# A change to a kernel

A Trainium2 kernel in Tile for eight cores. Each change is traced through the code before it is run; then its result is given, and at the end why.

## The inputs

From the reference program:

~~~python
kernel_name = 'mk_decoder_preln_d1_seqx_r4_a1b0ee'
~~~

The reference program's inputs, by name, type and shape, before any split over the cores:

~~~text
x: bfloat16 [4, 1024, 256]
ctx_1024: bfloat16 [4, 64, 256]
L0_attn_W_in: bfloat16 [256, 1024]
L0_attn_dw_kernel: bfloat16 [4, 512]
L0_attn_pw_kernel: bfloat16 [512, 512]
L0_attn_conv_bias: bfloat16 [512]
L0_attn_W_x: bfloat16 [512, 32]
L0_attn_W_dt: bfloat16 [16, 512]
L0_attn_b_dt: bfloat16 [512]
L0_attn_A_log: bfloat16 [512, 8]
L0_attn_D: bfloat16 [512]
L0_attn_W_out: bfloat16 [512, 256]
L0_xattn_Wq: bfloat16 [256, 1024]
L0_xattn_Wk: bfloat16 [256, 1024]
L0_xattn_Wv: bfloat16 [256, 1024]
L0_xattn_Wo: bfloat16 [1024, 256]
L0_xattn_bo: bfloat16 [256]
L0_ffn_wr: bfloat16 [256, 8]
L0_ffn_br: bfloat16 [8]
L0_ffn_w1: bfloat16 [8, 256, 1024]
L0_ffn_b1: bfloat16 [8, 1024]
L0_ffn_w2: bfloat16 [8, 1024, 256]
L0_ffn_b2: bfloat16 [8, 256]
~~~

## The kernel

This version passes the check below. Parts that the changes do not touch are left out, as marked.

~~~python
import concourse.bass as bass
from concourse import mybir
from concourse.libnrt import (
    PhysicalAddress,
    get_dma_mask_from_physical,
    logical_to_physical_core_id,
)
dt = mybir.dt
AF = mybir.ActivationFunctionType
OP = mybir.AluOpType
AX = mybir.AxisListType
ENG = mybir.EngineType
f32, f32r, bf16, f16, i32, u32 = dt.float32, dt.float32r, dt.bfloat16, dt.float16, dt.int32, dt.uint32
NARM = 512
NE = 8
NS = 704
NO = 3
BLK = [(0, 512), (512, 256), (768, 256)]
ROW0 = [0, 2, 3]
NB = len(BLK)
def input_shard_spec():
    b = ("core_a", "core_b")
# ... lines 23 to 32 left out
    }
def route(arm, src, dst):
    node = arm.node_id_4
    base = (arm.logical - arm.logical % 8) % 128
    ph = logical_to_physical_core_id(base + dst, node)
    me = logical_to_physical_core_id(base + src, node)
    mask = get_dma_mask_from_physical(me, ph)
    pa = PhysicalAddress.from_phys(ph, node_id=node)
    return dict(pid=pa.pnc, routing_id=pa.rid, dma_engine_mask=mask), bin(mask).count("1")
def kernel(tc, ins, outs):
# ... lines 43 to 47 left out
    ):
        xp_own = X.tile([32, 2, 512], f32, name="xp_own", offset=57344)
        xp_peer = X.tile([32, 2, 512], f32, name="xp_peer", offset=61440)
        yx = [K.tile([128, 4, ln // 2], f32r, name=f"yx{i}") for i, (_, ln) in enumerate(BLK)]
        gat = [nc.dram_tensor(f"gat_dram{i}", [8, 128, 256], bf16, kind="Internal") for i in range(4)]
        fin = K.tile([128, 4, 256], bf16, name="fin")
# ... lines 54 to 59 left out
def body(tc, nc, ins, out, K, X, cc, xp_own, xp_peer, yx, gat, fin):
    V, S, G, T, D = nc.vector, nc.scalar, nc.gpsimd, nc.tensor, nc.sync
    x, ctx = ins["x"], ins["ctx_1024"]
    Win, dw, pw = ins["L0_attn_W_in"], ins["L0_attn_dw_kernel"], ins["L0_attn_pw_kernel"]
    xb = X.tile([128, 8, 256], bf16, name="xb", offset=0)
    xv = x[0].rearrange("(t p) d -> p t d", p=128)
    winx = X.tile([128, 2, 512], bf16, name="winx", offset=4096)
    pwb = X.tile([128, 4, 256], bf16, name="pwb", offset=6144)
    dwr = X.tile([4, 512], bf16, name="dwr", offset=51200)
# ... lines 69 to 73 left out
    wxb = X.tile([128, 2, 32], bf16, name="wxb", offset=49408)
# ... lines 75 to 77 left out
    wzb = X.tile([128, 2, 256], bf16, name="wzb", offset=48128)
    D.dma_start(wzb[:], Win[:, bass.ds(half * 256 + 512, 256)].rearrange("(c p) e -> p c e", p=128))
    wdtb = X.tile([16, 256], bf16, name="wdtb", offset=50688)
    D.dma_start(wdtb[:], ins["L0_attn_W_dt"][:, :])
    vecb = K.tile([128, 3, 2], bf16, name="vecb")
    for i, n in enumerate(("L0_attn_conv_bias", "L0_attn_b_dt", "L0_attn_D")):
        D.dma_start(vecb[:, i, :], ins[n].rearrange("(c p) -> p c", p=128))
    alb = K.tile([128, 2, 8], bf16, name="alb")
    D.dma_start(alb[:], ins["L0_attn_A_log"].rearrange("(c p) n -> p c n", p=128))
    idf = K.tile([128, 128], f32, name="idf")
    G.memset(idf[:], 0.0)
    G.affine_select(out=idf[:], in_=idf[:], pattern=[[-1, 128]], compare_op=OP.not_equal, fill=1.0, base=0, channel_multiplier=1)
    idb = K.tile([128, 128], bf16, name="idb")
    S.copy(idb[:], idf[:])
    idr = K.tile([128, 128], f32r, name="idr")
    S.copy(idr[:], idf[:])
    onesr = K.tile([1, 128], bf16, name="onesr")
    V.memset(onesr[:], 1.0)
    epsb = K.tile([128, 1], f32, name="epsb")
    V.memset(epsb[:], 1e-5)
    zeros = K.tile([128, 512], bf16, name="zeros")
    V.memset(zeros[:], 0.0)
    mhalf = K.tile([128, 1], f32, name="mhalf")
    V.memset(mhalf[:], -0.5)
    xres = K.tile([128, 4, 256], bf16, name="xres")
    x2 = K.tile([128, 4, 256], f32, name="x2")
    l3b = K.tile([128, 4, 256], bf16, name="l3b")
    lg = K.tile([128, 4, 8], f32, name="lg")
    w1 = [None] * NE
    w2 = [None] * NE
    ENGS = {ENG.Activation, ENG.PE, ENG.DVE, ENG.Pool}
# ... lines 109 to 115 left out
    ):
        def sc_tile(shape, dtype=f32):
            return PC.tile(shape, dtype, name="pc", tag="pc")
        def pb_tile(shape, dtype=f32):
            return PD.tile(shape, dtype, name="pb", tag="pb")
        def pq_tile(shape, dtype=f32):
            return PM.tile(shape, dtype, name="mm", tag="mm")
        def py_tile(m, shape, dtype=f32):
            return PY.tile(shape, dtype, name=f"py{m}", tag=f"py{m}")
        turn = [0]
        def mm_tile(shape, dtype=f32):
            turn[0] += 1
            k = turn[0] % 8
            if k in (0, 2, 4):
                return pb_tile(shape, dtype)
            if k in (1, 5):
                return pq_tile(shape, dtype)
            if k == 3:
                return sc_tile(shape, dtype)
            return py_tile(0 if k == 6 else 1, shape, dtype)
        KT = X.tile([128, 8, 128], f32r, name="KT", offset=77824)
        VT = X.tile([128, 8, 128], bf16, name="VT", offset=81920)
        uT = X.tile([128, 2, 1027], f32r, name="uT", offset=28672)
        Pk = X.tile([128, 4, 4, 256], f32r, name="Pk", offset=12288)
        winT = X.tile([128, 4, 256], f32r, name="winT", offset=8192)
        Gw = X.tile([128, 2, 4, 256], f32r, name="Gw", offset=37888)
        xc, sz, delta = (
            [X.tile([128, 2, 512], dtype, name=f"{nm}{tb}", offset=o + 12288 * tb) for tb in range(2)]
            for nm, dtype, o in (("xc", f32r, 98304), ("sz", f32, 102400), ("delta", f32, 106496))
        )
        dwf = K.tile([128, 4, 4], f32, name="dwf")
        wx = X.tile([128, 2, 32], f32r, name="wx", offset=49152)
        wz = X.tile([128, 2, 256], f32r, name="wz", offset=46080)
        wdt = X.tile([16, 256], f32r, name="wdt", offset=49664)
        vec = C.tile([128, 3, 2], f32, name="vec")
        An = C.tile([128, 2, 8], f32, name="An")
        dD = C.tile([128, 2, 128], f32r, name="dD")
        bts = C.tile([128, 2, 4, 8], f32, name="bts")
        xds = C.tile([128, 2, 512], f32r, name="xds")
        hlast = C.tile([128, 2, 8, 1], f32, name="hlast")
        def pk(c, k, e):
            if e == "v":
                V.tensor_scalar(Pk[:, c, k, :], pwb[:, c, :], dwf[:, c, k : k + 1], None, op0=OP.mult)
            elif e == "s":
                S.activation(Pk[:, c, k, :], pwb[:, c, :], AF.Copy, scale=dwf[:, c, k : k + 1])
            else:
                G.tensor_scalar(Pk[:, c, k, :], pwb[:, c, :], dwf[:, c, k : k + 1], None, op0=OP.mult)
        us = {}
        def ln_rows(tb):
            st = R.tile([128, 4, 6], f32, name="st")
            mv = R.tile([128, 4, 2], f32, name="mv")
            for t in range(4):
                V.bn_stats(st[:, t, :], xb[:, tb * 4 + t, :])
                V.bn_aggr(mv[:, t, :], st[:, t, :])
            rs = R.tile([128, 4], f32, name="rs")
            S.activation(rs[:], mv[:, :, 1], AF.Sqrt, bias=epsb[:], scale=1.0)
            V.reciprocal(rs[:], rs[:])
            u = us[tb] = X.tile([128, 4, 256], f32r, name="u", bufs=2, offset=52224)
            for t in range(4):
                V.tensor_scalar(u[:, t, :], xb[:, tb * 4 + t, :], mv[:, t, 0:1], rs[:, t : t + 1], op0=OP.subtract, op1=OP.mult)
        def ln_T0(tb):
            for c in range(2):
                pt = mm_tile([128, 512])
                for t in range(4):
                    T.matmul(pt[:, t * 128 : (t + 1) * 128], us[tb][:, t, c * 128 : (c + 1) * 128], idr[:], start=True, stop=True)
                (S.copy if c else V.tensor_copy)(uT[:, c, 3 + tb * 512 : 3 + tb * 512 + 512], pt[:])
        def conv(tb, m):
            pc = mm_tile([128, 512])
            i = 0
            for c in range(2):
                for k in range(4):
                    T.matmul(pc[:], Gw[:, c, k, m * 128 : (m + 1) * 128], uT[:, c, tb * 512 + k : tb * 512 + k + 512], start=i == 0, stop=i == 7)
                    i += 1
            S.activation(xc[tb][:, m, :], pc[:], AF.Silu, bias=vec[:, 0, m : m + 1])
        def xdbl(tb):
            px = mm_tile([32, 512])
            for c in range(2):
                T.matmul(px[:], wx[:, c, :], xc[tb][:, c, :], start=c == 0, stop=c == 1)
            V.tensor_copy(xp_own[:, tb, :], px[:])
            for arm in tc.SwitchCoreId([ENG.Pool], n=NARM):
                r = arm.logical % 8
                to, n = route(arm, r, r ^ 1)
                cc.remote_dma(xp_peer[:, tb, :], xp_own[:, tb, :], remote_sem=cc.sems[tb], **to)
            cc.wait_inc(cc.sems[tb], n, acquire=[xp_peer[:, tb, :]])
        def zgate(tb, m):
            pz = mm_tile([128, 512])
            for c in range(2):
                T.matmul(pz[:], wz[:, c, m * 128 : (m + 1) * 128], uT[:, c, 3 + tb * 512 : 3 + tb * 512 + 512], start=c == 0, stop=c == 1)
            S.activation(sz[tb][:, m, :], pz[:], AF.Silu)
        def softplus(tb):
            V.tensor_add(xds[0:32, tb, :], xp_own[:, tb, :], xp_peer[:, tb, :])
            for m in range(2):
                pd = mm_tile([128, 512])
                T.matmul(pd[:], wdt[:, m * 128 : (m + 1) * 128], xds[0:16, tb, :], start=True, stop=True)
                S.activation(delta[tb][:, m, :], pd[:], AF.Softplus, bias=vec[:, 1, m : m + 1])
            pbt = mm_tile([128, 4, 8])
            for t in range(4):
                T.matmul(pbt[:, t, :], xds[:, tb, t * 128 : (t + 1) * 128], idr[:, 16:24], start=True, stop=True)
            V.tensor_copy(bts[:, tb], pbt[:])
        steps = [(b, n, m) for b in range(NB) for n in range(8) for m in range(2)]
        NK = len(steps)
        dus = {}
        bd, cbc, pbs, dAs, hs, hcs, pys, duT = {}, {}, {}, {}, {}, {}, {}, {}
        def span(b):
            t0, ln = BLK[b]
            return (t0 // 512, slice(t0 % 512, t0 % 512 + ln)), ln, ln // 128
        def do_du(b):
            (tb, ts), ln, _ = span(b)
            dus[b] = X.tile([128, 2, 512], f32r, name="du", offset=30720)
            duT[b] = X.tile([128, 4, 256], f32r, name="duT", bufs=2, offset=34816)
            for m in range(2):
                V.tensor_mul(dus[b][:, m, :ln], delta[tb][:, m, ts], xc[tb][:, m, ts].bitcast(f32))
        def do_du_T(b):
            du = dus[b]
            for t2 in range(BLK[b][1] // 256):
                pt = pq_tile([128, 512])
                for t in range(2):
                    for m in range(2):
                        o = (t2 * 2 + t) * 128
                        T.matmul(pt[:, (t * 2 + m) * 128 : (t * 2 + m + 1) * 128], du[:, m, o : o + 128], idr[:], start=True, stop=True)
                (V.tensor_copy if b == 0 and t2 else S.copy)(duT[b][:, t2 * 2 : t2 * 2 + 2, :], pt[:])
        def bcol(b, n):
            t0, ln = BLK[b]
            tb, q = divmod(t0 // 128, 4)
            return bts[:, tb, q : q + ln // 128, n : n + 1]
        def do_bd(b, n, eng):
            nt = span(b)[2]
            d = bd[b, n] = X.tile([128, 4, 128], f32r, name="bd", bufs=3, offset=0)
            if eng is S:
                for t in range(nt):
                    S.activation(d[:, t, :], idf[:], AF.Copy, scale=bcol(b, n)[:, t, :])
                return
            eng.tensor_tensor(
                d[:, :nt, :],
                idf[:].unsqueeze(1).to_broadcast([128, nt, 128]),
                bcol(b, n).to_broadcast([128, nt, 128]),
                op=OP.mult,
            )
        def do_cbc(b, n):
            t0, ln = BLK[b]
            pc = sc_tile([128, 512])
            T.matmul(pc[:, :ln], idr[:, 24 + n : 25 + n].to_broadcast([128, 128]), xds[:, t0 // 512, t0 % 512 : t0 % 512 + ln], start=True, stop=True)
            c = cbc[b, n] = X.tile([128, 512], f32, name="cbc", bufs=3, offset=43008)
            S.copy(c[:, :ln], pc[:, :ln])
        def do_dbu(k):
            b, n, m = steps[k]
            pb = pbs[k] = pb_tile([128, 512])
            for t in range(span(b)[2]):
                T.matmul(pb[:, t * 128 : (t + 1) * 128], duT[b][:, t, m * 128 : (m + 1) * 128], bd[b, n][:, t, :], start=True, stop=True)
        def do_dA(k):
            b, n, m = steps[k]
            (tb, ts), ln, _ = span(b)
            dA = dAs[k] = X.tile([128, 512], f32, name="dA", bufs=4, offset=6144)
            S.activation(dA[:, :ln], delta[tb][:, m, ts], AF.Exp, scale=An[:, m, n : n + 1])
        def do_scan(k):
            b, n, m = steps[k]
            ln = BLK[b][1]
            h = hs[k] = X.tile([128, 512], f32, name="h", bufs=4, offset=14336)
            init = 0.0 if b == 0 else hlast[:, m, n, :]
            V.tensor_tensor_scan(h[:, :ln], dAs[k][:, :ln], pbs[k][:, :ln], init, op0=OP.mult, op1=OP.add)
        def do_hc(k, eng):
            b, n, m = steps[k]
            ln = BLK[b][1]
            hc = hcs[k] = X.tile([128, 512], f32r, name="hc", bufs=4, offset=22528)
            eng.tensor_tensor(hc[:, :ln], hs[k][:, :ln], cbc[b, n][:, :ln], op=OP.mult)
            if b < NB - 1:
                eng.tensor_copy(hlast[:, m, n, :], hs[k][:, ln - 1 : ln])
        def do_acc(k):
            b, n, m = steps[k]
            ln = BLK[b][1]
            if n == 0:
                pys[b, m] = py_tile(m, [128, 512])
            T.matmul(pys[b, m][:, :ln], idr[:], hcs[k][:, :ln], start=n == 0, stop=False)
            T.matmul(pys[b, m][:, :ln], zeros[:, 0:128], zeros[:, :ln], start=False, stop=False)
        def finish(b, m):
# ... lines 291 to 293 left out
            yg = R.tile([128, 512], f32r, name="yg")
# ... lines 295 to 303 left out
            if m == 1:
                cc.wait_inc(cc.sems[6 + b], 2 * (n1 + n2), acquire=[yx[b][:]], expected_ns=3500)
        with tc.manual_schedule(engines=ENGS):
            G.memset(uT[:, :, 0:3].bitcast(f32), 0.0)
# ... lines 308 to 365 left out
        ctxb = K.tile([64, 256], bf16, name="ctxb")
        D.dma_start(ctxb[:], ctx[0])
        wkb = X.tile([128, 2, 1024], bf16, name="wkb", offset=65536)
        D.dma_start(wkb[:], ins["L0_xattn_Wk"].rearrange("(c p) e -> p c e", p=128))
        wqb = X.tile([128, 2, 1024], bf16, name="wqb", offset=69632)
        D.dma_start(wqb[:], ins["L0_xattn_Wq"].rearrange("(c p) e -> p c e", p=128))
        wvb = X.tile([128, 2, 1024], bf16, name="wvb", offset=73728)
        D.dma_start(wvb[:], ins["L0_xattn_Wv"].rearrange("(c p) e -> p c e", p=128))
        wob = X.tile([128, 8, 256], bf16, name="wob", offset=92160)
        D.dma_start(wob[:], ins["L0_xattn_Wo"].rearrange("(c p) e -> p c e", p=128))
        wo2b = X.tile([128, 4, 256], bf16, name="wo2b", offset=96256)
        D.dma_start(wo2b[:], ins["L0_attn_W_out"].rearrange("(c p) e -> p c e", p=128))
        for b, (t0, ln) in enumerate(BLK):
# ... lines 379 to 382 left out
        bob = K.tile([1, 256], bf16, name="bob")
        D.dma_start(bob[:], ins["L0_xattn_bo"].rearrange("(o e) -> o e", o=1))
        wrb = K.tile([128, 2, 8], bf16, name="wrb")
        D.dma_start(wrb[:], ins["L0_ffn_wr"].rearrange("(c p) e -> p c e", p=128))
        brb = K.tile([1, 8], bf16, name="brb")
        D.dma_start(brb[:], ins["L0_ffn_br"].rearrange("(o e) -> o e", o=1))
        b1b = K.tile([128, 1024], bf16, name="b1b")
        G.memset(b1b[:], 0.0)
        D.dma_start(b1b[0:8, :], ins["L0_ffn_b1"][:, :])
        b2b = K.tile([8, 256], bf16, name="b2b")
        D.dma_start(b2b[:], ins["L0_ffn_b2"][:, :])
        def load_w1(e):
            w1[e] = X.tile([128, 2, 1024], bf16, name=f"w1_{e}", offset=49152 + 4096 * e)
            D.dma_start(w1[e][:], ins["L0_ffn_w1"][e].rearrange("(c p) f -> p c f", p=128))
        def load_w2(e):
            w2[e] = X.tile([128, 8, 256], bf16, name=f"w2_{e}", offset=81920 + 4096 * e if e < 7 else 122880)
            D.dma_start(w2[e][:], ins["L0_ffn_w2"][e].rearrange("(k p) d -> p k d", p=128))
        for e in range(4):
            load_w1(e)
        wout = K.tile([128, 4, 256], f32r, name="wout")
        Mq = K.tile([128, 2, 1024], f32r, name="Mq")
        VW = K.tile([128, 8, 256], bf16, name="VW")
        wrr = K.tile([128, 2, 8], f32r, name="wrr")
        cT = K.tile([128, 2, 64], bf16, name="cT")
        def prep_attn():
            wqT = X.tile([128, 8, 256], f32r, name="wqT", offset=83968)
            pt = pq_tile([128, 2, 64], bf16)
            for c in range(2):
                T.transpose(pt[:, c, :], ctxb[:, c * 128 : (c + 1) * 128], idb[0:64, 0:64])
            yield
            S.copy(cT[:], pt[:])
            todo = []
            def kv(w, dst):
                pk = pq_tile([128, 8, 64])
                for j in range(8):
                    for c in range(2):
                        T.matmul(pk[:, j, :], w[:, c, j * 128 : (j + 1) * 128], cT[:, c, :], start=c == 0, stop=c == 1)
                def evac():
                    S.copy(dst[0:64, :, 0:64], pk[0:64])
                    S.copy(dst[64:128, :, 64:128], pk[64:128])
                return evac
            def qt(j2):
                pq = pq_tile([128, 2, 256], bf16)
                for j in range(2):
                    for c in range(2):
                        jj = j2 * 2 + j
                        T.transpose(pq[:, j, c * 128 : (c + 1) * 128], wqb[:, c, jj * 128 : (jj + 1) * 128], idb[:])
                return lambda: S.mul(wqT[:, j2 * 2 : j2 * 2 + 2, :], pq[:], 0.125)
            def mq(c, j2):
                pm = pq_tile([128, 512])
                for j in range(4):
                    jj = j2 * 4 + j
                    T.matmul(pm[:, j * 128 : (j + 1) * 128], wqT[:, jj, c * 128 : (c + 1) * 128], KT[:, jj, :], start=True, stop=True)
                return lambda: S.copy(Mq[:, c, j2 * 512 : (j2 + 1) * 512], pm[:])
            def vw(j2):
                pv = pq_tile([128, 2, 256])
                for j in range(2):
                    T.matmul(pv[:, j, :], VT[:, j2 * 2 + j, :], wob[:, j2 * 2 + j, :], start=True, stop=True)
                return lambda: S.copy(VW[:, j2 * 2 : j2 * 2 + 2, :], pv[:])
            work = [lambda j=j: qt(j) for j in range(2)] + [lambda: kv(wkb, KT), lambda: kv(wvb, VT)]
            work += [lambda j=j: qt(j) for j in range(2, 4)]
            work += [lambda j=j, c=c: mq(c, j) for j in range(2) for c in range(2)] + [lambda j=j: vw(j) for j in range(4)]
            last = None
            for w in work:
                nxt = w()
                if last:
                    last()
                last = nxt
                yield
            last()
            S.copy(wout[:], wo2b[:])
            S.copy(wrr[:], wrb[:])
            yield
        def rstd(src, mv, rs, st, tail):
            V.bn_stats(st[:], src)
            V.bn_aggr(mv[:], st[:])
            if tail:
                V.tensor_scalar(rs[:], mv[:, 1:2], 1e-5, None, op0=OP.add)
                G.tensor_tensor(rs[:], rs[:], mhalf[:], op=OP.pow)
                return
            S.activation(rs[:], mv[:, 1:2], AF.Ln, bias=epsb[:], scale=1.0)
            S.activation(rs[:], rs[:], AF.Exp, scale=-0.5)
        def post(tb, tk, tile):
            i = ROW0[tb] + tk
            p1 = tile([128, 256])
            for c in range(4):
                T.matmul(p1[:], yx[tb][:, c, tk * 128 : (tk + 1) * 128], wout[:, c, :], start=c == 0, stop=c == 3)
            yield
            x1 = R.tile([128, 256], f32, name="x1")
            adds[i] = V.tensor_add(x1[:], p1[:], xres[:, i, :])
            st = R.tile([128, 6], f32, name="st2")
            mv = R.tile([128, 2], f32, name="mv2")
            rs = R.tile([128, 1], f32, name="rs2")
            rstd(x1[:], mv, rs, st, tb == NB - 1)
            yield
            l2 = R.tile([128, 256], f32r, name="l2")
            V.tensor_scalar(l2[:], x1[:], mv[:, 0:1], rs[:], op0=OP.subtract, op1=OP.mult)
            pt = tile([128, 2, 128])
            for c in range(2):
                T.matmul(pt[:, c, :], l2[:, c * 128 : (c + 1) * 128], idr[:], start=True, stop=True)
            lT = R.tile([128, 2, 128], f32r, name="l2T")
            S.copy(lT[:], pt[:])
            yield
            ex = R.tile([128, 16, 64], bf16, name="ex")
            mx = R.tile([128, 16], f32, name="mx")
            su = R.tile([128, 16], f32, name="su")
            sub = R.tile([128, 16], bf16, name="sub")
            for hf in range(2):
                hh = slice(hf * 8, hf * 8 + 8)
                ps = tile([128, 8, 64])
                for c in range(2):
                    T.matmul(ps[:], lT[:, c, :], Mq[:, c, hf * 512 : (hf + 1) * 512], start=c == 0, stop=c == 1)
                yield
                V.tensor_reduce(mx[:, hh], ps[:], axis=AX.X, op=OP.max)
                sm = R.tile([128, 8, 64], f32, name="sm")
                V.tensor_tensor(sm[:], ps[:], mx[:, hh].unsqueeze(2).to_broadcast([128, 8, 64]), op=OP.subtract)
                S.activation(ex[:, hh, :], sm[:], AF.Exp)
            yield
            pa = tile([128, 8, 128], bf16)
            aT = R.tile([128, 8, 128], bf16, name="aT")
            for hf in range(2):
                hh = slice(hf * 8, hf * 8 + 8)
                V.tensor_reduce(su[:, hh], ex[:, hh, :], axis=AX.X, op=OP.add)
                with nc.allow_low_precision("softmax weights are bf16"):
                    V.reciprocal(sub[:, hh], su[:, hh])
                V.tensor_tensor(ex[:, hh, :], ex[:, hh, :], sub[:, hh].unsqueeze(2).to_broadcast([128, 8, 64]), op=OP.mult)
# ... lines 509 to 513 left out
            for j in range(8):
                T.matmul(po[:], aT[:, j, :], VW[:, j, :], start=j == 0, stop=False)
            T.matmul(po[:], onesr[:], bob[:], start=False, stop=True)
            yield
            V.tensor_add(x2[:, i, :], po[:], x1[:])
            rstd(x2[:, i, :], mv, rs, st, tb == NB - 1)
            yield
            l3 = R.tile([128, 256], f32r, name="l3")
            V.tensor_scalar(l3[:], x2[:, i, :], mv[:, 0:1], rs[:], op0=OP.subtract, op1=OP.mult)
            pt = tile([128, 2, 128])
            for c in range(2):
                T.matmul(pt[:, c, :], l3[:, c * 128 : (c + 1) * 128], idr[:], start=True, stop=True)
            l3T = R.tile([128, 2, 128], f32r, name="l3T")
            S.copy(l3T[:], pt[:])
            S.copy(l3b[:, i, :], l3[:].bitcast(f32))
            yield
            pr = tile([128, 8])
            for c in range(2):
# ... lines 532 to 535 left out
        adds = {}
        fill = []
        def filler():
            while fill:
                try:
                    next(fill[0])
                    return
                except StopIteration:
                    fill.pop(0)
        def both(gens):
            gens = list(gens)
            while gens:
                for g in list(gens):
                    try:
                        next(g)
                    except StopIteration:
                        gens.remove(g)
                        continue
                    yield
        if True:
            fill.append(prep_attn())
            do_cbc(0, 0)
            do_du_T(0)
# ... lines 559 to 561 left out
            for k in range(NK + 2):
                if k < NK:
                    b, n, m = steps[k]
                    if m == 0 and k + 4 < NK:
                        b4, n4, _ = steps[k + 4]
                        do_bd(b4, n4, G)
                    if m == 0 and k + 2 < NK:
                        b2, n2, _ = steps[k + 2]
                        do_cbc(b2, n2)
# ... lines 571 to 578 left out
                if k >= 2:
                    do_acc(k - 2)
                    pb_, pn, pm_ = steps[k - 2]
                    if pn == 7:
                        finish(pb_, pm_)
                        if pm_ == 1 and pb_ == 0:
                            for e in range(4, 8):
                                load_w2(e)
                        if pm_ == 1 and pb_ < NB - 1:
                            fill.append(both([post(pb_, t, pq_tile) for t in range(BLK[pb_][1] // 256)]))
                if k == 15:
                    while fill:
                        filler()
                    for e in range(4):
# ... lines 593 to 595 left out
                if k >= 19:
                    filler()
            while fill:
                filler()
        moe_k = moe_consts(nc, K, b1b, idb, pq_tile)
        M = Moe(tc, nc, ins, K, X, C, cc, idr, idb, lg, l3b, x2, b2b, b1b, w1, w2, fin, gat, moe_k)
        turn = [0, 0]
        def a_tile(shape, dtype=f32):
            turn[0] += 1
            return sc_tile(shape, dtype) if turn[0] % 4 == 0 else pb_tile(shape, dtype)
        def c_tile(shape, dtype=f32):
            turn[1] += 1
            k = turn[1] % 4
            return pq_tile(shape, dtype) if k % 2 == 0 else py_tile(k // 2, shape, dtype)
        p2 = post(2, 0, a_tile)
        r0 = M.route(0, c_tile)
        for _ in range(3):
            next(r0)
        next(p2)
        next(p2)
        M.after = adds[3]
        for g in (p2, r0, M.route(1, a_tile), M.dispatch(0, c_tile), M.dispatch(1, a_tile), M.ffn(0, c_tile), M.ffn(1, a_tile)):
            for _ in g:
                pass
    for arm in tc.SwitchCoreId([ENG.SP], n=NARM):
        if arm.logical % 8 == 0:
            for blk, (t0, ln) in enumerate(BLK):
                for k in range(ln // 256):
                    D.dma_start(
                        out[:, t0 : t0 + ln, :].rearrange("b (h k p) d -> k b h (p d)", h=2, p=128)[k],
                        gat[ROW0[blk] + k][:, :, :].rearrange("(b h) p d -> b h (p d)", b=4),
                    )
def moe_consts(nc, C, b1b, idb, tile):
    V, G, T = nc.vector, nc.gpsimd, nc.tensor
    io = C.tile([128, NS], f16, name="io")
    G.iota(io[:], pattern=[[1, NS]], base=0, channel_multiplier=0, allow_small_or_imprecise_dtypes=True)
    io8 = C.tile([128, 8], f32, name="io8")
    G.iota(io8[:], pattern=[[1, 8]], base=0, channel_multiplier=0, allow_small_or_imprecise_dtypes=True)
    e64 = C.tile([128, 8], f32, name="e64")
    G.iota(e64[:], pattern=[[64, 8]], base=0, channel_multiplier=0, allow_small_or_imprecise_dtypes=True)
    iop = C.tile([128, 6], f32, name="iop")
    G.iota(iop[:], pattern=[[128, 6]], base=0, channel_multiplier=1, allow_small_or_imprecise_dtypes=True)
    ltri = C.tile([128, 128], bf16, name="ltri")
    G.memset(ltri[:], 1.0)
    G.affine_select(out=ltri[:], in_=ltri[:], pattern=[[1, 128]], compare_op=OP.is_gt, fill=0.0, base=0, channel_multiplier=-1)
    onesm = C.tile([128, 128], bf16, name="onesm")
    G.memset(onesm[:], 1.0)
    lim = C.tile([128, 8, NO], f32, name="lim")
    G.iota(lim[:], pattern=[[0, 8], [64, NO]], base=64, channel_multiplier=0, allow_small_or_imprecise_dtypes=True)
    esel = C.tile([128, 8, 64], bf16, name="esel")
    G.memset(esel[:], 1.0)
    G.affine_select(out=esel[:], in_=esel[:], pattern=[[1, 8], [0, 64]], compare_op=OP.is_equal, fill=0.0, base=0, channel_multiplier=-1)
    b1T = C.tile([128, 64], f32, name="b1T")
    pt = tile([128, 8, 8], bf16)
    for f in range(8):
        T.transpose(pt[:, f, :], b1b[0:8, f * 128 : (f + 1) * 128], idb[0:8, 0:8])
    nc.scalar.copy(b1T[:].rearrange("p (e f) -> p f e", e=8), pt[:])
    return io, io8, e64, iop, ltri, onesm, lim, esel, b1T
class Moe:
    def __init__(self, tc, nc, ins, K, X, C, cc, idr, idb, lg, l3b, x2, b2b, b1b, w1, w2, fin, gat, consts):
        self.__dict__.update(locals())
        self.b1T = consts[8]
        self.pos, self.tei, self.esel, self.wo1, self.wo2, self.PT, self.ohT, self.xs = {}, {}, {}, {}, {}, {}, {}, {}
    def route(self, tb, tile):
        nc, C, X = self.nc, self.C, self.X
        V, S, G, T, D = nc.vector, nc.scalar, nc.gpsimd, nc.tensor, nc.sync
        io, io8, e64, iop, ltri, onesm, lim, _, _ = self.consts
        t = lambda shape, dtype, name: C.tile(shape, dtype, name=f"{name}_{tb}")
        ix = t([128, 2, 8], u32, "ix8")
        mx = t([128, 2, 8], f32, "mx8")
# ... lines 666 to 702 left out
        te = t([128, NO, 8], f32, "te")
        V.tensor_tensor(te[:], incl[:].unsqueeze(1).to_broadcast([128, NO, 8]), io8[:, 0:NO].unsqueeze(2).to_broadcast([128, NO, 8]), op=OP.is_le)
        tef = t([128, NO], f32, "tef")
        V.tensor_reduce(tef[:], te[:], axis=AX.X, op=OP.add)
        V.tensor_scalar(tef[:], tef[:], 7.0, None, op0=OP.min)
        tei = self.tei[tb] = t([1, NO], i32, "tei")
        V.tensor_copy(tei[:], tef[0:1, :])
        es = self.esel[tb] = t([128, NO, 64], bf16, "es")
        V.tensor_tensor(es[:], tef[:].unsqueeze(2).to_broadcast([128, NO, 64]), iop[:, 0:1].unsqueeze(2).to_broadcast([128, NO, 64]), op=OP.is_equal)
        self.wo1[tb], self.wo2[tb] = [], []
        for o in range(NO):
            e = D.value_load(tei[0:1, o : o + 1], min_val=0, max_val=7)
            a = X.tile([128, 2, 1024], bf16, name=f"wo1_{o}", offset=4096 * o)
            da = D.dma_start(a[:], self.ins["L0_ffn_w1"][bass.ds(e, 1)].rearrange("o (c p) f -> p (o c) f", p=128))
            b = X.tile([128, 8, 256], bf16, name=f"wo2_{o}", offset=110592 + 4096 * o)
            db = D.dma_start(b[:], self.ins["L0_ffn_w2"][bass.ds(e, 1)].rearrange("o (k p) d -> p (o k) d", p=128))
            if tb == 0:
                for d in (da, db):
                    self.tc.add_manual_dep(
                        d.ins,
                        self.after.ins.name,
                        mybir.DependencyInfo(mybir.DependencyClass.Sync, mybir.DependencyReason.DATA),
                        reason="leave the queues to the exchange of the last block",
                    )
            self.wo1[tb].append(a)
            self.wo2[tb].append(b)
        yield
    def dispatch(self, tb, tile):
        nc, C, X = self.nc, self.C, self.X
        V, S, G, T, D = nc.vector, nc.scalar, nc.gpsimd, nc.tensor, nc.sync
        io, _, _, iop, _, _, _, _, _ = self.consts
        pos = self.pos[tb]
        P = X.tile([128, 2, NS], bf16, name=f"P{tb}", offset=16384 + 22528 * tb)
        for i in range(2):
            V.tensor_scalar(P[:, i, :], io[:], pos[:, i : i + 1], None, op0=OP.is_equal)
        xs = self.xs[tb] = X.tile([128, 2, NS], bf16, name=f"xs{tb}", offset=19200 + 2816 * tb)
        for n0, n1 in ((0, 512), (512, NS)):
            for d in range(2):
                pm = tile([128, n1 - n0])
                for i in range(2):
                    T.matmul(pm[:], self.l3b[:, tb * 2 + i, d * 128 : (d + 1) * 128], P[:, i, n0:n1], start=i == 0, stop=i == 1)
                (V.tensor_copy if d else S.copy)(xs[:, d, n0:n1], pm[:])
            yield
        posr = X.tile([128, 2, 128], f32r, name=f"posr{tb}", offset=41728 + 1024 * tb)
        V.tensor_copy(posr[:], pos[:].unsqueeze(2).to_broadcast([128, 2, 128]))
        pp = tile([128, 2, 128])
        for i in range(2):
            T.matmul(pp[:, i, :], posr[:, i, :], self.idr[:], start=True, stop=True)
        posb = X.tile([128, 256], f16, name=f"posb{tb}", offset=43776 + 512 * tb)
        S.copy(posb[:], pp[:].rearrange("p i t -> p (i t)"))
        PT = self.PT[tb] = X.tile([128, 6, 256], bf16, name=f"PT{tb}", offset=24832 + 3072 * tb)
        for j in range(6):
            V.tensor_scalar(PT[:, j, :], posb[:], iop[:, j : j + 1], None, op0=OP.is_equal)
        yield
    def ffn(self, tb, tile):
        nc, C, X, cc, tc = self.nc, self.C, self.X, self.cc, self.tc
        V, S, G, T, D = nc.vector, nc.scalar, nc.gpsimd, nc.tensor, nc.sync
        esel = self.consts[7]
        xs = self.xs[tb]
        ys = X.tile([128, 6, 256], bf16, name="ys", offset=30976)
        hg = {}
        def up(t):
            if t < NE:
                wa, sel = self.w1[t], esel[:, t, :]
            else:
                wa, sel = self.wo1[tb][t - NE], self.esel[tb][:, t - NE, :]
            ph = tile([128, 8, 64])
            for f in range(8):
                if tb == 0:
                    T.matmul(ph[:, f, :], self.b1b[:, f * 128 : (f + 1) * 128], sel, start=True, stop=False)
                for c in range(2):
                    T.matmul(ph[:, f, :], wa[:, c, f * 128 : (f + 1) * 128], xs[:, c, t * 64 : (t + 1) * 64], start=tb == 1 and c == 0, stop=c == 1)
            g = hg[t] = X.tile([128, 8, 64], bf16, name="hg", bufs=4, offset=34048)
            if tb == 1:
                if t < NE:
                    bias = self.b1T[:, t * 8 : (t + 1) * 8]
                else:
                    ev = V.value_load(self.tei[tb][0:1, t - NE : t - NE + 1], min_val=0, max_val=7)
                    bias = self.b1T[:, bass.ds(ev * 8, 8)]
                hb = X.tile([128, 8, 64], f32, name="hb", bufs=2, offset=44800)
                V.tensor_tensor(hb[:], ph[:], bias.unsqueeze(2).to_broadcast([128, 8, 64]), op=OP.add)
                ph = hb
            S.activation(g[:], ph[:], AF.Gelu)
        def down(j):
            py = tile([128, 256])
            n = 2 if j < 5 else 1
            for f in range(8):
                for q in range(n):
                    t = 2 * j + q
                    wb = self.w2[t] if t < NE else self.wo2[tb][t - NE]
                    T.matmul(py[q * 64 : q * 64 + 64, :], hg[t][:, f, :], wb[:, f, :], start=f == 0, stop=f == 7, tile_position=(0, q * 64))
            V.tensor_copy(ys[0 : 64 * n, j, :], py[0 : 64 * n, :])
        for j in range(7):
            if j < 6:
                up(2 * j)
                yield
                if j < 5:
                    up(2 * j + 1)
                    yield
            if j > 0:
                down(j - 1)
                yield
        for k in range(2):
            i = tb * 2 + k
            pf = tile([128, 256])
            T.matmul(pf[:], self.ohT[tb][:, k, :], self.b2b[:], start=True, stop=False)
            for j in range(6):
                n = 128 if j < 5 else 64
                T.matmul(pf[:], self.PT[tb][0:n, j, k * 128 : (k + 1) * 128], ys[0:n, j, :], start=False, stop=j == 5)
            V.tensor_add(self.fin[:, i, :], pf[:], self.x2[:, i, :])
            for arm in tc.SwitchCoreId([ENG.Pool], n=NARM):
# ... lines 814 to 816 left out
                if r == 0:
                    cc.wait_inc(cc.sems[2 + i], sum(route(arm, q, 0)[1] for q in range(8)), acquire=[self.gat[i][:, :, :]])
            yield
~~~

## The check

Each version is built for the chip and then run in the instruction-level simulator with its race detector on. The run must end, and the outputs must be finite and agree with the reference within bounds. A version can fail by a data race, a semaphore race, a deadlock, NaN or inf, wrong values, a read of memory that it has not written, or a refusal by the build. The simulator fills memory that was never written with NaN and refuses most reads of bytes that still belong to an earlier tile. Tile gives a tile its slot at its first write; tiles of one tag take their slots in the order in which the code first writes them, while other ready work may be reordered; a deadlock over slots is found when the kernel is built.

## Change 1, to the kernel above

~~~diff
--- before.py
+++ after.py
@@ -219,10 +219,17 @@
         def span(b):
             t0, ln = BLK[b]
             return (t0 // 512, slice(t0 % 512, t0 % 512 + ln)), ln, ln // 128
+        def work(b, name, dtype, bufs, offset):
+            ln = BLK[b][1]
+            return X.tile([128, ln], dtype, name=name if ln == 512 else name + "s", bufs=bufs, offset=offset)
+        def work2(b, name, bufs, offset):
+            ln = BLK[b][1]
+            return X.tile([128, 2, ln], f32r, name=name if ln == 512 else name + "s", bufs=bufs, offset=offset)
         def do_du(b):
             (tb, ts), ln, _ = span(b)
-            dus[b] = X.tile([128, 2, 512], f32r, name="du", offset=30720)
-            duT[b] = X.tile([128, 4, 256], f32r, name="duT", bufs=2, offset=34816)
+            dus[b] = work2(b, "du", 1, 30720)
+            duT[b] = work2(b, "duT", 1 if b == 0 else 2, 34816)
+            duT[b] = duT[b].rearrange("p m (t c) -> p (m t) c", c=256)
             for m in range(2):
                 V.tensor_mul(dus[b][:, m, :ln], delta[tb][:, m, ts], xc[tb][:, m, ts].bitcast(f32))
         def do_du_T(b):
@@ -240,7 +247,7 @@
             return bts[:, tb, q : q + ln // 128, n : n + 1]
         def do_bd(b, n, eng):
             nt = span(b)[2]
-            d = bd[b, n] = X.tile([128, 4, 128], f32r, name="bd", bufs=3, offset=0)
+            d = bd[b, n] = work(b, "bd", f32r, 3, 0).rearrange("p (t c) -> p t c", c=128)
             if eng is S:
                 for t in range(nt):
                     S.activation(d[:, t, :], idf[:], AF.Copy, scale=bcol(b, n)[:, t, :])
@@ -255,7 +262,7 @@
             t0, ln = BLK[b]
             pc = sc_tile([128, 512])
             T.matmul(pc[:, :ln], idr[:, 24 + n : 25 + n].to_broadcast([128, 128]), xds[:, t0 // 512, t0 % 512 : t0 % 512 + ln], start=True, stop=True)
-            c = cbc[b, n] = X.tile([128, 512], f32, name="cbc", bufs=3, offset=43008)
+            c = cbc[b, n] = work(b, "cbc", f32, 3, 43008)
             S.copy(c[:, :ln], pc[:, :ln])
         def do_dbu(k):
             b, n, m = steps[k]
@@ -265,20 +272,22 @@
         def do_dA(k):
             b, n, m = steps[k]
             (tb, ts), ln, _ = span(b)
-            dA = dAs[k] = X.tile([128, 512], f32, name="dA", bufs=4, offset=6144)
+            dA = dAs[k] = work(b, "dA", f32, 4, 6144)
             S.activation(dA[:, :ln], delta[tb][:, m, ts], AF.Exp, scale=An[:, m, n : n + 1])
         def do_scan(k):
             b, n, m = steps[k]
             ln = BLK[b][1]
-            h = hs[k] = X.tile([128, 512], f32, name="h", bufs=4, offset=14336)
+            h = hs[k] = work(b, "h", f32, 4, 14336)
             init = 0.0 if b == 0 else hlast[:, m, n, :]
             V.tensor_tensor_scan(h[:, :ln], dAs[k][:, :ln], pbs[k][:, :ln], init, op0=OP.mult, op1=OP.add)
         def do_hc(k, eng):
             b, n, m = steps[k]
             ln = BLK[b][1]
-            hc = hcs[k] = X.tile([128, 512], f32r, name="hc", bufs=4, offset=22528)
+            hc = hcs[k] = work(b, "hc", f32r, 4, 22528)
             eng.tensor_tensor(hc[:, :ln], hs[k][:, :ln], cbc[b, n][:, :ln], op=OP.mult)
-            if b < NB - 1:
+            if b == 1:
+                S.copy(hlast[:, m, n, :], hs[k][:, ln - 1 : ln])
+            elif b == 0:
                 eng.tensor_copy(hlast[:, m, n, :], hs[k][:, ln - 1 : ln])
         def do_acc(k):
             b, n, m = steps[k]
@@ -462,6 +471,13 @@
                 return
             S.activation(rs[:], mv[:, 1:2], AF.Ln, bias=epsb[:], scale=1.0)
             S.activation(rs[:], rs[:], AF.Exp, scale=-0.5)
+        def normalize(dst, src, mv, rs, tail):
+            if tail:
+                V.tensor_scalar(dst, src, mv[:, 0:1], rs[:], op0=OP.subtract, op1=OP.mult)
+            else:
+                nb = R.tile([128, 1], f32, name="nb")
+                V.scalar_tensor_tensor(nb[:], mv[:, 0:1], -1.0, rs[:], op0=OP.mult, op1=OP.mult)
+                S.activation(dst, src, AF.Identity, bias=nb[:], scale=rs[:])
         def post(tb, tk, tile):
             i = ROW0[tb] + tk
             p1 = tile([128, 256])
@@ -476,7 +492,7 @@
             rstd(x1[:], mv, rs, st, tb == NB - 1)
             yield
             l2 = R.tile([128, 256], f32r, name="l2")
-            V.tensor_scalar(l2[:], x1[:], mv[:, 0:1], rs[:], op0=OP.subtract, op1=OP.mult)
+            normalize(l2[:], x1[:], mv, rs, tb == NB - 1)
             pt = tile([128, 2, 128])
             for c in range(2):
                 T.matmul(pt[:, c, :], l2[:, c * 128 : (c + 1) * 128], idr[:], start=True, stop=True)
@@ -484,7 +500,7 @@
             S.copy(lT[:], pt[:])
             yield
             ex = R.tile([128, 16, 64], bf16, name="ex")
-            mx = R.tile([128, 16], f32, name="mx")
+            mx = R.tile([128, 16], f32r, name="mx")
             su = R.tile([128, 16], f32, name="su")
             sub = R.tile([128, 16], bf16, name="sub")
             for hf in range(2):
@@ -493,10 +509,15 @@
                 for c in range(2):
                     T.matmul(ps[:], lT[:, c, :], Mq[:, c, hf * 512 : (hf + 1) * 512], start=c == 0, stop=c == 1)
                 yield
-                V.tensor_reduce(mx[:, hh], ps[:], axis=AX.X, op=OP.max)
-                sm = R.tile([128, 8, 64], f32, name="sm")
-                V.tensor_tensor(sm[:], ps[:], mx[:, hh].unsqueeze(2).to_broadcast([128, 8, 64]), op=OP.subtract)
-                S.activation(ex[:, hh, :], sm[:], AF.Exp)
+                with nc.allow_low_precision("the max is only a shift"):
+                    V.tensor_reduce(mx[:, hh], ps[:], axis=AX.X, op=OP.max)
+                pm = sc_tile([8, 128])
+                T.matmul(pm[:], mx[:, hh], idr[:], start=True, stop=True)
+                nm = R.tile([8, 128], f32r, name="nm")
+                S.mul(nm[:], pm[:], -1.0)
+                T.matmul(ps[:], nm[:], idr[0:8, 0:8].unsqueeze(2).to_broadcast([8, 8, 64]), start=False, stop=True, skip_group_check=True)
+                yield
+                S.activation(ex[:, hh, :], ps[:], AF.Exp)
             yield
             pa = tile([128, 8, 128], bf16)
             aT = R.tile([128, 8, 128], bf16, name="aT")
@@ -519,7 +540,7 @@
             rstd(x2[:, i, :], mv, rs, st, tb == NB - 1)
             yield
             l3 = R.tile([128, 256], f32r, name="l3")
-            V.tensor_scalar(l3[:], x2[:, i, :], mv[:, 0:1], rs[:], op0=OP.subtract, op1=OP.mult)
+            normalize(l3[:], x2[:, i, :], mv, rs, tb == NB - 1)
             pt = tile([128, 2, 128])
             for c in range(2):
                 T.matmul(pt[:, c, :], l3[:, c * 128 : (c + 1) * 128], idr[:], start=True, stop=True)
@@ -552,6 +573,14 @@
                         gens.remove(g)
                         continue
                     yield
+        moe_k = moe_consts(nc, K, b1b, idb, pq_tile)
+        M = Moe(tc, nc, ins, K, X, C, R, cc, idr, idb, lg, l3b, x2, b2b, b1b, w1, w2, fin, gat, moe_k)
+        def first_half(t):
+            for _ in both([post(0, 0, t), post(0, 1, t)]):
+                yield
+            for g in (M.route(0, t), M.dispatch(0, t), M.up0(t)):
+                for _ in g:
+                    yield
         if True:
             fill.append(prep_attn())
             do_cbc(0, 0)
@@ -564,7 +593,7 @@
                     b, n, m = steps[k]
                     if m == 0 and k + 4 < NK:
                         b4, n4, _ = steps[k + 4]
-                        do_bd(b4, n4, G)
+                        do_bd(b4, n4, S if b4 and n4 % 2 else G)
                     if m == 0 and k + 2 < NK:
                         b2, n2, _ = steps[k + 2]
                         do_cbc(b2, n2)
@@ -585,7 +614,10 @@
                             for e in range(4, 8):
                                 load_w2(e)
                         if pm_ == 1 and pb_ < NB - 1:
-                            fill.append(both([post(pb_, t, pq_tile) for t in range(BLK[pb_][1] // 256)]))
+                            if pb_ == 0:
+                                fill.append(first_half(pq_tile))
+                            else:
+                                fill[:] = [both(fill + [post(pb_, 0, pq_tile)])]
                 if k == 15:
                     while fill:
                         filler()
@@ -597,24 +629,23 @@
                     filler()
             while fill:
                 filler()
-        moe_k = moe_consts(nc, K, b1b, idb, pq_tile)
-        M = Moe(tc, nc, ins, K, X, C, cc, idr, idb, lg, l3b, x2, b2b, b1b, w1, w2, fin, gat, moe_k)
         turn = [0, 0]
         def a_tile(shape, dtype=f32):
             turn[0] += 1
-            return sc_tile(shape, dtype) if turn[0] % 4 == 0 else pb_tile(shape, dtype)
+            return pb_tile(shape, dtype)
         def c_tile(shape, dtype=f32):
             turn[1] += 1
             k = turn[1] % 4
             return pq_tile(shape, dtype) if k % 2 == 0 else py_tile(k // 2, shape, dtype)
         p2 = post(2, 0, a_tile)
-        r0 = M.route(0, c_tile)
-        for _ in range(3):
-            next(r0)
         next(p2)
         next(p2)
         M.after = adds[3]
-        for g in (p2, r0, M.route(1, a_tile), M.dispatch(0, c_tile), M.dispatch(1, a_tile), M.ffn(0, c_tile), M.ffn(1, a_tile)):
+        M.fetch(0)
+        def route1():
+            yield from M.route(1, a_tile)
+            M.fetch(1)
+        for g in (p2, route1(), M.dispatch(1, a_tile), M.ffn(0, c_tile), M.ffn(1, a_tile)):
             for _ in g:
                 pass
     for arm in tc.SwitchCoreId([ENG.SP], n=NARM):
@@ -652,7 +683,7 @@
     nc.scalar.copy(b1T[:].rearrange("p (e f) -> p f e", e=8), pt[:])
     return io, io8, e64, iop, ltri, onesm, lim, esel, b1T
 class Moe:
-    def __init__(self, tc, nc, ins, K, X, C, cc, idr, idb, lg, l3b, x2, b2b, b1b, w1, w2, fin, gat, consts):
+    def __init__(self, tc, nc, ins, K, X, C, R, cc, idr, idb, lg, l3b, x2, b2b, b1b, w1, w2, fin, gat, consts):
         self.__dict__.update(locals())
         self.b1T = consts[8]
         self.pos, self.tei, self.esel, self.wo1, self.wo2, self.PT, self.ohT, self.xs = {}, {}, {}, {}, {}, {}, {}, {}
@@ -707,12 +738,14 @@
         V.tensor_scalar(tef[:], tef[:], 7.0, None, op0=OP.min)
         tei = self.tei[tb] = t([1, NO], i32, "tei")
         V.tensor_copy(tei[:], tef[0:1, :])
-        es = self.esel[tb] = t([128, NO, 64], bf16, "es")
-        V.tensor_tensor(es[:], tef[:].unsqueeze(2).to_broadcast([128, NO, 64]), iop[:, 0:1].unsqueeze(2).to_broadcast([128, NO, 64]), op=OP.is_equal)
+        yield
+    def fetch(self, tb):
+        nc, X, D = self.nc, self.X, self.nc.sync
+        tei = self.tei[tb]
         self.wo1[tb], self.wo2[tb] = [], []
         for o in range(NO):
             e = D.value_load(tei[0:1, o : o + 1], min_val=0, max_val=7)
-            a = X.tile([128, 2, 1024], bf16, name=f"wo1_{o}", offset=4096 * o)
+            a = X.tile([128, 2, 1024], bf16, name=f"wo1_{o}", offset=(6144, 14336, 22528)[o])
             da = D.dma_start(a[:], self.ins["L0_ffn_w1"][bass.ds(e, 1)].rearrange("o (c p) f -> p (o c) f", p=128))
             b = X.tile([128, 8, 256], bf16, name=f"wo2_{o}", offset=110592 + 4096 * o)
             db = D.dma_start(b[:], self.ins["L0_ffn_w2"][bass.ds(e, 1)].rearrange("o (k p) d -> p (o k) d", p=128))
@@ -726,16 +759,15 @@
                     )
             self.wo1[tb].append(a)
             self.wo2[tb].append(b)
-        yield
     def dispatch(self, tb, tile):
         nc, C, X = self.nc, self.C, self.X
         V, S, G, T, D = nc.vector, nc.scalar, nc.gpsimd, nc.tensor, nc.sync
         io, _, _, iop, _, _, _, _, _ = self.consts
         pos = self.pos[tb]
-        P = X.tile([128, 2, NS], bf16, name=f"P{tb}", offset=16384 + 22528 * tb)
+        P = X.tile([128, 2, NS], bf16, name=f"P{tb}", offset=43008 if tb else 3072)
         for i in range(2):
             V.tensor_scalar(P[:, i, :], io[:], pos[:, i : i + 1], None, op0=OP.is_equal)
-        xs = self.xs[tb] = X.tile([128, 2, NS], bf16, name=f"xs{tb}", offset=19200 + 2816 * tb)
+        xs = self.xs[tb] = X.tile([128, 2, NS], bf16, name=f"xs{tb}", offset=46080)
         for n0, n1 in ((0, 512), (512, NS)):
             for d in range(2):
                 pm = tile([128, n1 - n0])
@@ -743,46 +775,52 @@
                     T.matmul(pm[:], self.l3b[:, tb * 2 + i, d * 128 : (d + 1) * 128], P[:, i, n0:n1], start=i == 0, stop=i == 1)
                 (V.tensor_copy if d else S.copy)(xs[:, d, n0:n1], pm[:])
             yield
-        posr = X.tile([128, 2, 128], f32r, name=f"posr{tb}", offset=41728 + 1024 * tb)
+        posr = X.tile([128, 2, 128], f32r, name=f"posr{tb}", offset=30720 if tb else 32768)
         V.tensor_copy(posr[:], pos[:].unsqueeze(2).to_broadcast([128, 2, 128]))
         pp = tile([128, 2, 128])
         for i in range(2):
             T.matmul(pp[:, i, :], posr[:, i, :], self.idr[:], start=True, stop=True)
-        posb = X.tile([128, 256], f16, name=f"posb{tb}", offset=43776 + 512 * tb)
+        posb = X.tile([128, 256], f16, name=f"posb{tb}", offset=31744 if tb else 33792)
         S.copy(posb[:], pp[:].rearrange("p i t -> p (i t)"))
-        PT = self.PT[tb] = X.tile([128, 6, 256], bf16, name=f"PT{tb}", offset=24832 + 3072 * tb)
+        PT = self.PT[tb] = X.tile([128, 6, 256], bf16, name=f"PT{tb}", offset=3072 if tb else 38912)
         for j in range(6):
             V.tensor_scalar(PT[:, j, :], posb[:], iop[:, j : j + 1], None, op0=OP.is_equal)
         yield
+    def up0(self, tile):
+        nc, X = self.nc, self.X
+        self.hp = [X.tile([128, 4, 8, 64], bf16, name=f"hp{g}", offset=(18432, 26624)[g]) for g in range(2)]
+        for t in range(NE):
+            wa, sel = self.w1[t], self.consts[7][:, t, :]
+            ph = tile([128, 8, 64])
+            for f in range(8):
+                nc.tensor.matmul(ph[:, f, :], self.b1b[:, f * 128 : (f + 1) * 128], sel, start=True, stop=False)
+                for c in range(2):
+                    nc.tensor.matmul(ph[:, f, :], wa[:, c, f * 128 : (f + 1) * 128], self.xs[0][:, c, t * 64 : (t + 1) * 64], start=False, stop=c == 1)
+            nc.scalar.copy(self.hp[t // 4][:, t % 4], ph[:])
+            yield
+    def gelu0(self, g):
+        self.nc.scalar.activation(self.hp[g][:], self.hp[g][:], AF.Gelu)
     def ffn(self, tb, tile):
         nc, C, X, cc, tc = self.nc, self.C, self.X, self.cc, self.tc
         V, S, G, T, D = nc.vector, nc.scalar, nc.gpsimd, nc.tensor, nc.sync
-        esel = self.consts[7]
-        xs = self.xs[tb]
-        ys = X.tile([128, 6, 256], bf16, name="ys", offset=30976)
+        ys = X.tile([128, 6, 256], bf16, name=f"ys{tb}", offset=0)
         hg = {}
         def up(t):
+            xs = self.xs[tb]
             if t < NE:
-                wa, sel = self.w1[t], esel[:, t, :]
+                wa, bias = self.w1[t], self.b1T[:, t * 8 : (t + 1) * 8]
             else:
-                wa, sel = self.wo1[tb][t - NE], self.esel[tb][:, t - NE, :]
+                wa = self.wo1[tb][t - NE]
+                ev = V.value_load(self.tei[tb][0:1, t - NE : t - NE + 1], min_val=0, max_val=7)
+                bias = self.b1T[:, bass.ds(ev * 8, 8)]
             ph = tile([128, 8, 64])
             for f in range(8):
-                if tb == 0:
-                    T.matmul(ph[:, f, :], self.b1b[:, f * 128 : (f + 1) * 128], sel, start=True, stop=False)
                 for c in range(2):
-                    T.matmul(ph[:, f, :], wa[:, c, f * 128 : (f + 1) * 128], xs[:, c, t * 64 : (t + 1) * 64], start=tb == 1 and c == 0, stop=c == 1)
-            g = hg[t] = X.tile([128, 8, 64], bf16, name="hg", bufs=4, offset=34048)
-            if tb == 1:
-                if t < NE:
-                    bias = self.b1T[:, t * 8 : (t + 1) * 8]
-                else:
-                    ev = V.value_load(self.tei[tb][0:1, t - NE : t - NE + 1], min_val=0, max_val=7)
-                    bias = self.b1T[:, bass.ds(ev * 8, 8)]
-                hb = X.tile([128, 8, 64], f32, name="hb", bufs=2, offset=44800)
-                V.tensor_tensor(hb[:], ph[:], bias.unsqueeze(2).to_broadcast([128, 8, 64]), op=OP.add)
-                ph = hb
-            S.activation(g[:], ph[:], AF.Gelu)
+                    T.matmul(ph[:, f, :], wa[:, c, f * 128 : (f + 1) * 128], xs[:, c, t * 64 : (t + 1) * 64], start=c == 0, stop=c == 1)
+            hb = self.R.tile([128, 8, 64], f32, name="hb")
+            V.tensor_tensor(hb[:], ph[:], bias.unsqueeze(2).to_broadcast([128, 8, 64]), op=OP.add)
+            hg[t] = X.tile([128, 8, 64], bf16, name="hg", bufs=4, offset=34816)
+            S.activation(hg[t][:], hb[:], AF.Gelu)
         def down(j):
             py = tile([128, 256])
             n = 2 if j < 5 else 1
@@ -792,16 +830,29 @@
                     wb = self.w2[t] if t < NE else self.wo2[tb][t - NE]
                     T.matmul(py[q * 64 : q * 64 + 64, :], hg[t][:, f, :], wb[:, f, :], start=f == 0, stop=f == 7, tile_position=(0, q * 64))
             V.tensor_copy(ys[0 : 64 * n, j, :], py[0 : 64 * n, :])
-        for j in range(7):
-            if j < 6:
-                up(2 * j)
+        if tb == 0:
+            for g in range(2):
+                self.gelu0(g)
+                for t in range(4 * g, 4 * g + 4):
+                    hg[t] = self.hp[g][:, t % 4]
+            yield
+            for j in range(6):
+                if j > 3:
+                    for t in range(2 * j, min(2 * j + 2, NE + NO)):
+                        up(t)
+                down(j)
                 yield
-                if j < 5:
-                    up(2 * j + 1)
+        else:
+            for j in range(7):
+                if j < 6:
+                    up(2 * j)
                     yield
-            if j > 0:
-                down(j - 1)
-                yield
+                    if j < 5:
+                        up(2 * j + 1)
+                        yield
+                if j > 0:
+                    down(j - 1)
+                    yield
         for k in range(2):
             i = tb * 2 + k
             pf = tile([128, 256])
~~~

### Trace

1. Diff, hunk by hunk.
 - `work`/`work2`: X tiles of exact length; tags gain "s" for the 256-long blocks (dus, duTs, bds, cbcs, dAs, hs, hcs) at the old offsets.
 - `do_hc`: the b==1 `hlast` copy goes to ScalarE.
 - `normalize`: new R tag `nb`, ScalarE Identity.
 - `post`: `mx` becomes f32r, the max is subtracted by a matmul into `ps`; new `pm` (pc bank) and R tag `nm`; `sm` is gone.
 - `moe_consts`, `M` move before the loop; `first_half` puts post, route, dispatch and `up0` of half 0 into the filler.
 - `do_bd` alternates S and G; block 1's post is interleaved with what remains.
 - `a_tile` drops pc; `fetch` is split from `route`; `es` is dropped.
 - Moe buffers get new offsets; `up0`/`gelu0`/`hp`; `hb` moves to R; `ffn` is reordered.

2. Do the short tiles cover their use? `work2(b,"duT",...)` is [128,2,ln]; "p m (t c) -> p (m t) c" with c=256 gives [128,4,256] for ln=512 and [128,2,256] for ln=256. `do_du_T` writes `t2*2 : t2*2+2`: 0:2 and 2:4 for block 0, 0:2 for the others. `bd` gives nt=4 or 2, as `span(b)[2]`. `prep_attn` assigns its own local `work`, so the new function is not shadowed elsewhere.

3. Layout of X, in bytes. Block 0: bd 0–6144, dA 6144–14336, h 14336–22528, hc 22528–30720, du 30720–34816, duT 34816–38912, cbc 43008–49152. Short: bds 0–3072, dAs 6144–10240, hs 14336–18432, hcs 22528–26624, dus 30720–32768, duTs 34816–38912, cbcs 43008–46080. Half 0 of the MoE: P0 3072–5888, hp0 18432–22528, hp1 26624–30720, posr0 32768–33792, posb0 33792–34304, PT0 38912–41984, xs0 46080–48896. These fit in the space that short tiles leave, so they may be written while blocks 1 and 2 scan.

4. Block change: could bds wait for ever on bd? At k=12 (n=6), `do_bd(1,0,...)` takes bytes 0–1024 under a bd slot of block 0. Its readers are the `do_dbu` matmuls of block 0, which need neither the new bds nor duTs. The same holds for duTs over duT: the copy holds one mm bank until the last block-0 `do_dbu`, and that matmul uses pb. This is a stall, not a cycle, as far as the printed lines go; the calls of `do_du` and `do_dbu` are left out.

5. `hlast` for b==1: `S.copy(hlast[:, m, n, :], hs[k][:, ln-1:ln])` is a legal [128,1] SBUF copy, and block 2's scan reads it as `init`. The writer precedes that reader in the code, so Tile has the dependency.

6. The max by matmul. `mx[:, hh]` is [128,8] f32r; `T.matmul(pm, mx, idr)` gives [8,128]; `nm` is its negative; `nm.T @ idr[0:8,0:8]` broadcast gives -max[q,h] over 64 columns. `ps` is 8*64*4 = 2048 bytes, one bank. Does `start=False` add? The Trainium skill on PSUM says a matmul without `first_mm` adds where the written bit is set, and that engine reads leave the bits alone. The score matmuls set every column; `pm` lies in another bank, so its start does not clear them. The vector read before it is ordered by Tile. A rounded max only shifts the softmax. `allow_low_precision` covers the f32r reduce.

7. `normalize`: nb = mean*(-1)*rs, out = rs*x + nb, equal to (x-mean)*rs. Identity takes a pointer bias and scale, and nb is written two lines before. Legal.

8. `up0`: `start=True` on the bias matmul, then two with `start=False` per f. Each f begins by clearing the bank's bits, but earlier f columns are complete, so nothing is lost. The copy stores bf16 pre-activations in `hp[t//4][:, t%4]`, all eight t. `gelu0` reads and writes the same bytes, element for element. `b1b`, `w1` and `consts[7]` all exist before; the load of w1[4..7] is in left-out lines at k==15, before k=19.

9. `self.esel` is no longer filled; is it read? `up` now takes only `b1T` for t>=8, and `up0` uses `consts[7]`. No reader is left. `R` is passed into `Moe`, so `self.R` resolves.

10. `ffn(0)`: j=0..3 use hp views, j=4 runs up(8), up(9), j=5 runs up(10); every hg of 0..10 exists before its `down`.

11. xs1 shares 46080 with xs0, and `dispatch(1)` is coded before `ffn(0)`, whose up(8..10) reads `self.xs[0]`. Overwritten early? Tile gives the bytes at the first write and releases xs0 only after all its accessors, so xs1's copies wait. Is there a cycle? `dispatch(1)` holds pb banks; `ffn(0)` takes mm/py banks, hg, hb, ys0, wo1 and wo2. None of these needs xs1. wo1 is already the same pattern: `M.fetch(1)` rewrites it before `ffn(0)` in code. This section is outside the printed `manual_schedule` block, so ready work may pass. No cycle.

12. End offsets: wo1 at 6144, 14336, 22528 sits over dAs, hs, hcs, done by then and not touching hp0 or hp1. P1 43008–45824, posr1 30720–31744 and PT1 3072–6144 replace dead tiles; posr1's upper neighbour is posb1 at 31744. ys0 and ys1 share 0–3072; ys1 waits for the `pf` matmuls of half 0. hg 34816–38912 ends before PT0.

13. `fetch(0)` uses `self.after = adds[3]`: post(2)'s second `next` sets it, and it is assigned before the call. `tei[0]` comes from `first_half`, drained by `while fill`.

14. The interleaving: block 1's finish falls at k=33. `both(fill + [post(1,0)])` opens a third `x1`. With only two R slots, x1 of block 1 would wait for post 0's `V.tensor_add(x2...)`, which could close a cycle. The R slot count and the yields before `po` are left out, so this stays open; three slots dissolve it.

15. pc tag: `pm` is freed by `S.mul` in the same step; `do_cbc` tiles are freed by their copy, whose cbc slot needs only earlier `hc`. No hold-up. R trades `sm` for `hb` of equal size; `nm` adds 512 bytes a slot, and the total cannot be formed.

16. Weighing: arithmetic, layout and PSUM flags close. The riskiest new access is xs1 over xs0, closed by the release after up(8..10) with `ffn(0)` on `c_tile`. The open point is a slot deadlock at build time among three posts, possible but not shown by printed lines. The forecast is a pass, with deadlock as the main alternative.

Verdict before the run: it passes the check (chance of passing: 62 in 100).

### Result

The version passed the check.

## Why change 1 passed

A near version deadlocked:

~~~text
concourse.bass_interp.DeadlockException: Deadlock detected!
Tile mm_4218 (needed by I-4219, InstMatmult from kernel.py::515) is waiting for a slot of tag 'mm' (without tag= or offset=, a tile's tag is its name) of pool 'pmm' (bufs=2); all of that tag's slots are held by mm_4188, mm_4195.
Tile bds_6874 (needed by I-6875, InstTensorTensor from kernel.py::255) is waiting for a slot of tag 'offset=0 bytes=1024 bufs=3 align_bytes=32' of pool 'xpool' (bufs=3); all of that tag's slots are held by bds_6608, bds_6717, bds_6780.
[cut]
~~~

From that version to this one (the hunks that bear on the fault; 8 others are left out):

~~~diff
--- before.py
+++ after.py
@@ -512,5 +512,5 @@
                 with nc.allow_low_precision("the max is only a shift"):
                     V.tensor_reduce(mx[:, hh], ps[:], axis=AX.X, op=OP.max)
-                pm = tile([8, 128])
+                pm = sc_tile([8, 128])
                 T.matmul(pm[:], mx[:, hh], idr[:], start=True, stop=True)
                 nm = R.tile([8, 128], f32r, name="nm")
~~~

The easiest break was a PSUM slot cycle in `post`. `both([post(0, 0, t), post(0, 1, t)])` runs two posts in turn on tag 'mm', which the message gives as bufs=2. Each post writes its scores into `ps = tile([128, 8, 64])`, yields, and keeps `ps` until `S.activation(ex[:, hh, :], ps[:], AF.Exp)`. Both slots are then full of scores.

The near version asked for a third 'mm' tile there, `pm = tile([8, 128])`. The negated maximum must pass through `pm` before Exp can free either `ps`, so the wait can never end. The message agrees: the blocked instruction is an InstMatmult at kernel.py::515, which by the hunk's numbering is `T.matmul(pm[:], mx[:, hh], idr[:], ...)`. The holders mm_4188 and mm_4195 are likely the two `ps` tiles. The bds wait is likely a consequence, with blocked matmuls holding its readers back.

`pm = sc_tile([8, 128])` moves the tile to tag 'pc', where `S.mul(nm[:], pm[:], -1.0)` frees it at once. The deciding rule, that a tile waits for a slot of its own tag, comes from the message and the check's text. The near build yields no program, so nothing of it reaches a chip.

The trace in hindsight. The forecast was right. Step 15 decided it, but only in part: "`pm` is freed by `S.mul` in the same step" closes the 'pc' side. No step counted the two live `ps` tiles that fill 'mm', so the reason `pm` had to leave that tag was missed.

Two slips change nothing. Step 1 says that tags gain "s", but the message gives bds the tag 'offset=0 bytes=1024 bufs=3 align_bytes=32', so only the names gain it. Step 7 has `nb` written two lines before its use, and the diff shows one. Recounted: the block 1 finish at k=33, and the byte ranges of step 3.

Step 14 rested on unseen R slots and yields, and step 8 on an unseen `load_w1` call; step 4 left the calls of `do_du` and `do_dbu` open. Step 11's scheduling claim holds for the printed block, which is closed by the indentation of `ctxb = K.tile([64, 256], bf16, name="ctxb")`; whether left-out lines open another block around the end section is unseen. The result settles the R deadlock doubt of step 14: the passing version has no such cycle in this build.

To carry over. When interleaved generators each hold a PSUM tile across a yield, count the held tiles against the tag's bufs before adding another tile that must be written before they can be released. Give the helper tile a tag that does not depend on that release.
